# A change to a kernel

A Trainium2 kernel in raw Bass. Each change is traced through the code before it is run; then its result is given, and at the end why.

## The inputs

From the reference program:

~~~python
kernel_name = 'mk_prb_d2_jaxref_r8_e541f4'
~~~

The reference program's inputs, by name, type and shape:

~~~text
L0_attn_x: float32 [8, 512, 128]
L0_attn_ln_gamma: float32 [128]
L0_attn_ln_beta: float32 [128]
L0_attn_w_qkv: float32 [128, 384]
L0_attn_b_qkv: float32 [384]
L0_attn_w_out: float32 [128, 128]
L0_attn_b_out: float32 [128]
L0_ffn_wq: float32 [128, 128]
L0_ffn_wk: float32 [128, 128]
L0_ffn_wv: float32 [128, 128]
L0_ffn_wp: float32 [128, 128]
L0_ffn_wo: float32 [128, 128]
L0_ffn_ln1_g: float32 [128]
L0_ffn_ln1_b: float32 [128]
L0_ffn_ln2_g: float32 [128]
L0_ffn_ln2_b: float32 [128]
L0_ffn_sel_w: float32 [128, 32]
L0_ffn_keys: float32 [32, 128, 128]
L0_ffn_values: float32 [32, 128, 128]
L1_attn_Wqk: float32 [128, 128]
L1_attn_bqk: float32 [128]
L1_attn_gamma: float32 [2, 128]
L1_attn_beta: float32 [2, 128]
L1_attn_Wv: float32 [128, 128]
L1_attn_bv: float32 [128]
L1_attn_rel_emb: float32 [32, 1]
L1_ffn_ln_w: float32 [128]
L1_ffn_ln_b: float32 [128]
L1_ffn_router_w: float32 [128, 8]
L1_ffn_gate_w: float32 [8, 128, 256]
L1_ffn_up_w: float32 [8, 128, 256]
L1_ffn_down_w: float32 [8, 256, 128]
L1_ffn_sh_gate: float32 [128, 256]
L1_ffn_sh_up: float32 [128, 256]
L1_ffn_sh_down: float32 [256, 128]
~~~

## The kernel

This version passes the check below. Parts that the changes do not touch are left out, as marked.

~~~python
from contextlib import ExitStack
import numpy as np
import concourse.bass as bass
from concourse import mybir
ALU = mybir.AluOpType
ACT = mybir.ActivationFunctionType
AX = mybir.AxisListType
F32 = mybir.dt.float32
F32R = mybir.dt.float32r
U32 = mybir.dt.uint32
I32 = mybir.dt.int32
PE_ENGINE = mybir.EngineType.PE
SP_ENGINE = mybir.EngineType.SP
P = 128
TT = 4
T = P * TT
HD = 8
HG = 4
NG = 4
E0, TOPK = 32, 4
E1 = 8
EPS = 1e-5
MAX_BUCKETS, MAX_DISTANCE = 32, 128
SHIFTS = 7
ERF_P = 0.3275911
FAR = 1e15
ERF_A = (0.254829592, -0.284496736, 1.421413741, -1.453152027, 1.061405429)
KIND = (0, 0, 1, 0, 1, 0, 1, 1)
HEADS_OF = (0, 1, 0, 2, 1, 3, 2, 3)
GROUPS = 2 * NG
LAST_REL, LAST_PLAIN = 5, 7
PV = (5, 10, 13, 17)
TOKENS = 4096
CAP = TOKENS + P
ROW1 = P + 4
TILES0 = TOKENS * TOPK // P + E0
TILES1 = TOKENS // P + E1
SORT0, SORT1 = TILES0 // 4, TILES1 // 4
def attention_steps(rounds):
    slots = {}
    def put(slot, what, g, n=0):
        slots.setdefault(slot, []).append((what, g, n))
    for g in range(GROUPS * rounds):
        put(16 * g - 2, "shift", g)
    for g in range(GROUPS * rounds):
        for n in range(16):
            put(16 * g + n, "prob", g, n)
    for it in range(rounds):
        b = 128 * it
        for n in range(3):
            put(b - 54 + n, "stats", it, n)
        for n in range(4):
            put(b - 49 + n, "scale", it, n)
        for n in range(2):
            put(b - 45 + n, "sum", it, n)
        put(b - 42, "zT", it)
        put(b - 40, "proj", it, 0)
        put(b - 34, "proj", it, 1)
        put(b - 24, "v", it, 0)
        put(b + 10, "v", it, 1)
        r = b + 16 * LAST_REL
        put(r + 25, "onT", it, 0)
        put(r + 27, "out", it, 0)
        for n in range(3):
            put(r + 28 + n, "ln2_stats", it, n)
        for n in range(2):
            put(r + 32 + n, "ln2_scale", it, n)
        put(r + 36, "x2T", it)
        put(r + 38, "sel", it)
        for n, slot in enumerate((40, 42, 43, 45, 46, 47, 48)):
            put(r + slot, "top4", it, n)
        for n in range(TT * TOPK):
            put(r + 44 + n, "gated", it, n)
        put(r + 51, "rank", it)
        for n in range(3):
            put(r + 53 + n, "rows", it, n)
        for n in range(TT * TOPK):
            put(r + 62 + 4 * n, "scatter", it, n)
        put(b + 16 * LAST_PLAIN + 25, "onT", it, 1)
        put(b + 16 * LAST_PLAIN + 27, "out", it, 1)
    for g in range(GROUPS * rounds):
        put(16 * g - 27, "rep", g)
        put(16 * g - 27, "mask", g)
        for h in range(HG):
            if KIND[g % GROUPS] == 0:
                put(16 * g - 25 + 4 * h, "rot", g, h)
                put(16 * g - 23 + 4 * h, "rot_split", g, h)
        for m in range(16):
            put(16 * g - 20 + m, "max", g, m)
        for t in range(TT):
            put(16 * g + PV[t], "pv", g, t)
        put(16 * g + PV[3] + 1, "acc", g)
        put(16 * g + PV[3] + 5, "heads", g)
    return [step for slot in sorted(slots) for step in slots[slot]]
def layer1_steps(rounds):
    slots = {}
    for r in range(rounds):
        for n in range(TT * TOPK):
            slots.setdefault(30 * r - 30 + 3 * n // 2, []).append(("gather", r, n))
        for slot, what in ((0, "x1"), (3, "stats"), (7, "scale"), (9, "xfT"), (9, "xe"), (10, "resid"), (10, "xn1T"),
                           (12, "router"), (13, "top1"), (14, "qk"), (15, "v1l"), (16, "q1"), (17, "rank"), (17, "gate0"),
                           (18, "gate1"), (18, "xes"), (19, "rows"), (20, "sim"), (22, "up0"), (23, "up1"), (24, "lap0"),
                           (25, "down"), (25, "sign"), (32, "lap1"), (34, "lap2"), (37, "lap3"), (40, "attv"), (43, "fin")):
            slots.setdefault(30 * r + slot, []).append((what, r, 0))
        for n in range(TT):
            slots.setdefault(30 * r + 21 + n, []).append(("scatter", r, n))
    return [step for slot in sorted(slots) for step in slots[slot]]
def order_of(steps, names):
    return {step: i for i, step in enumerate(s for s in steps if s[0] in names)}
def build(nc, io, out):
    rounds = io["x"].shape[0]
    steps = attention_steps(rounds)
    steps1 = layer1_steps(rounds)
    MISC = order_of(steps, ("zT", "v", "shift", "heads", "onT", "out", "x2T", "sel", "rank"))
    PAIR = order_of(steps, ("proj", "rep", "rot"))
    RING1 = order_of(steps, ("max",))
    RING2 = order_of(steps, ("prob",))
    NORM = order_of([s for s in steps if s[2] == 2], ("stats", "ln2_stats"))
    PROJ = order_of(steps, ("proj",))
    MISC1 = order_of(steps1, ("xfT", "router", "rank"))
    SIDE1 = order_of(steps1, ("xn1T", "v1l"))
    xs0 = nc.dram_tensor("xs0", (CAP * E0 + P, P), F32, kind="Internal").ap()
    ys0 = nc.dram_tensor("ys0", (TILES0 * P, P), F32, kind="Internal").ap()
    xs1 = nc.dram_tensor("xs1", (CAP * E1 + P, ROW1), F32, kind="Internal").ap()
    ys1 = nc.dram_tensor("ys1", (TOKENS + TILES1 * P, P), F32, kind="Internal").ap()
    ctx = ExitStack()
    with ctx:
        base = (nc.sbuf_base + 63) // 64 * 64
        cursor = [base]
        def at(name, shape, dt, where):
            return nc.alloc_sbuf_tensor_at(name, shape, dt, offset=where)
        def size(shape):
            return (int(np.prod(shape[1:])) * 4 + 31) // 32 * 32
        def sb(name, shape, dt=F32):
            t = at(name, shape, dt, cursor[0])
            cursor[0] += size(shape)
            return t
        def region(*layouts):
            start, end = cursor[0], cursor[0]
            got = []
            for layout in layouts:
                here = start
                for name, shape, dt in layout:
                    got.append(at(name, shape, dt, here))
                    here += size(shape)
                end = max(end, here)
            cursor[0] = end
            return got
        ident = sb("ident", [P, P])
        strip = sb("strip", [P, NG, 9, 32], F32R)
        headmask = sb("headmask", [P, HG])
        iota = sb("iota", [P, E0])
        room = sb("room", [P, E0])
        tri = sb("tri", [P, P])
        below = sb("below", [P, P])
        ones = sb("ones", [P, P])
        zeros = sb("zeros", [P, ROW1])
        pos_hi = sb("pos_hi", [P, T], F32R)
        pos_lo = sb("pos_lo", [P, T], F32R)
        cos_t = sb("cos_t", [P, T])
        sin_t = sb("sin_t", [P, T])
        biasl = sb("biasl", [P, T])
        w_att = sb("w_att", [P, 2, 3 * P])
        w_o = sb("w_o", [P, 2, P])
        w_l1 = sb("w_l1", [P, 2, P])
        w_sel = sb("w_sel", [P, E0])
        w_rt = sb("w_rt", [P, E1])
        wpu = sb("wpu", [P, 4 * HG, 192], F32R)
        cols = sb("cols", [P, 24])
        rows = sb("rows", [P, 7, P])
        neghalf = sb("neghalf", [P, 2 * TT])
        vext = sb("vext", [P, 2, TT, 4 * HG, 16])
        acc_all = sb("acc_all", [P, rounds, TT, P])
        slots0 = sb("slots0", [P, rounds, TT * TOPK], I32)
        slotf = sb("slotf", [P, rounds, TT * TOPK])
        choice = sb("choice", [P, rounds, TT * TOPK])
        cums = sb("cums", [P, TT + 1, E0])
        cums1 = sb("cums1", [P, TT + 1, E1])
        stat = sb("stat", [P, TT, 6])
        mv = sb("mv", [P, TT, 2])
        var = sb("var", [P, 2 * TT])
        rstd = sb("rstd", [P, 2 * TT])
        tiles_i = sb("tiles_i", [P, TILES0], I32)
        tiles_f = sb("tiles_f", [P, TILES0])
        spare = sb("spare", [P, 1])
        pool_spare = sb("pool_spare", [P, 1])
        (u_hi, u_lo, probs, kmask, qrep, q_hi, q_lo, k_hi, k_lo, krep, negmax, rot_a, rot_b, o_sb, on_tm, out_tm,
         x_in, xn, z_tm, hT0, hT1, rden, src, x2_tm, xk, sg0, eqt, mask0, m8, i8, base0,
         _, prep_t, prep_e, pm_f, pos_f, onehot, relc, shift, colrows,
         keys, vals, gate_up, down_w, zin, xinT, h_tm, hT, y_tm, ends, past, width, expert_i,
         place_i, tail_i, count, moved, chosen, hop,
         yk, xn1, z1, xfT, xn1T, qkT, q1T, k1T, _, v1, lz, la, lt, lp, sgn, sg, hm, xe, xes, lg, m81, i81, mask1,
         base1, sc1, o1, zin1, xinT1, sg1, hm1, hmT1, y1_tm, ends1, past1, width1, expert1_i,
         place1_i, tail1_i, count1, slots1, choice1, slot1f, tokens1, apart1) = region(
            [("u_hi", [P, 2, HG, T], F32R), ("u_lo", [P, 2, HG, T], F32R),
             ("probs", [P, 8, T], F32), ("kmask", [P, 3 * HG, T], F32R), ("qrep", [P, 3, T], F32R),
             ("q_hi", [P, 2, T], F32R), ("q_lo", [P, 2, T], F32R), ("k_hi", [P, 2, T], F32R),
             ("k_lo", [P, 2, T], F32R), ("krep", [P, T], F32), ("negmax", [P, 2, TT, 32], F32),
             ("rot_a", [P, 2, T], F32), ("rot_b", [P, 2, T], F32), ("o_sb", [P, T], F32),
             ("on_tm", [P, 2, TT, P], F32), ("out_tm", [P, T], F32), ("x_in", [P, TT, P], F32),
             ("xn", [P, 2, TT, P], F32), ("z_tm", [P, TT, P], F32), ("hT0", [P, T], F32), ("hT1", [P, T], F32),
             ("rden", [P, TT, HG], F32), ("src", [P, TT, P], F32),
             ("x2_tm", [P, TT, P], F32), ("xk", [P, TT, TOPK, P], F32),
             ("sg0", [P, TT, E0], F32), ("eqt", [P, TT, TOPK, E0], F32), ("mask0", [P, TT, E0], F32),
             ("m8", [P, TT, 8], F32), ("i8", [P, TT, 8], U32), ("base0", [P, TT, E0], F32)],
            [("prep_place", [P, 8, T], F32), ("prep_t", [P, T + P], F32), ("prep_e", [P, T + P], F32),
             ("pm_f", [P, P], F32), ("pos_f", [P, T], F32), ("onehot", [MAX_BUCKETS, T + P], F32),
             ("relc", [MAX_BUCKETS, 1], F32), ("shift", [P, 2, SHIFTS], F32), ("colrows", [16, P], F32)],
            [("keys", [P, E0 * P], F32), ("vals", [P, E0 * P], F32), ("gate_up", [P, E1 + 1, 4 * P], F32),
             ("down_w", [P, E1 + 1, 2 * P], F32), ("zin", [P, 4, 4, P], F32), ("xinT", [P, 2, T], F32),
             ("h_tm", [P, 2, T], F32), ("hT", [P, 2, T], F32), ("y_tm", [P, 3, 4, P], F32),
             ("ends", [E0, 32], F32),
             ("past", [E0, TILES0], F32), ("width", [E0, 32], F32), ("expert_i", [1, TILES0], I32),
             ("place_i", [1, TILES0], I32), ("tail_i", [1, E0], I32), ("count", [E0, 32], F32), ("moved", [P, E0], F32), ("chosen", [P, TT * TOPK, E0], F32), ("hop", [P, TT * TOPK], F32)],
            [("yk", [P, 2, TT, TOPK, P], F32),
             ("xn1", [P, 2, TT, P], F32), ("z1", [P, TT, P], F32), ("xfT", [P, T], F32), ("xn1T", [P, T], F32),
             ("qkT", [P, T], F32), ("q1T", [P, T], F32), ("k1T", [P, T], F32),
             ("weights_place", [P, (E1 + 1) * 6 * P], F32), ("v1", [P, TT, P], F32),
             ("lz", [P, 10 * P], F32), ("la", [P, 10 * P], F32), ("lt", [P, 10 * P], F32), ("lp", [P, 10 * P], F32),
             ("sgn", [P, 10 * P], F32), ("sg", [P, 2, T], F32), ("hm", [P, 2, T], F32), ("xe", [P, TT, P], F32),
             ("xes", [P, TT, ROW1], F32), ("lg", [P, TT, E1], F32), ("m81", [P, TT, 8], F32), ("i81", [P, TT, 8], U32),
             ("mask1", [P, TT, E1], F32), ("base1", [P, TT, E1], F32),
             ("sc1", [P, TT], F32), ("o1", [P, T], F32),
             ("zin1", [P, 3, 4, ROW1], F32), ("xinT1", [P, 2, T], F32), ("sg1", [P, 4, 2 * P], F32),
             ("hm1", [P, 2, 4, 2 * P], F32), ("hmT1", [P, 2, 2 * T], F32), ("y1_tm", [P, 2, 4, P], F32),
             ("ends1", [E1, 32], F32), ("past1", [E1, TILES1], F32),
             ("width1", [E1, 32], F32), ("expert1_i", [1, TILES1], I32), ("place1_i", [1, TILES1], I32),
             ("tail1_i", [1, E1], I32),
             ("count1", [E1, 32], F32),
             ("slots1", [P, TT], I32), ("choice1", [P, TT], F32), ("slot1f", [P, TT], F32), ("tokens1", [P, TILES1], I32), ("apart1", [P, 4], F32)])
        assert cursor[0] <= nc.sbuf_usable_end, (cursor[0], nc.sbuf_usable_end)
        def bank(name, shape):
            return ctx.enter_context(nc.psum_tensor(name, shape, F32))
        ring1 = bank("ring1", [P, 2, T])
        ring2 = bank("ring2", [P, 2, T])
        acc = bank("acc", [P, T])
        pair = bank("pair", [P, 2, T])
        misc = bank("misc", [P, T])
        def sem(name):
            return ctx.enter_context(nc.semaphore(name))
        w_loaded = sem("w_loaded")
        act_prep = sem("act_prep")
        dve_prep = sem("dve_prep")
        pe_prep = sem("pe_prep")
        pool_prep = sem("pool_prep")
        dve_step = sem("dve_step")
        act_step = sem("act_step")
        pool_step = sem("pool_step")
        prep_done = sem("prep_done")
        x_loaded = sem("x_loaded")
        x_used = sem("x_used")
        var_ready = sem("var_ready")
        rstd_ready = sem("rstd_ready")
        z_ready = sem("z_ready")
        misc_full = sem("misc_full")
        misc_free = sem("misc_free")
        pair_full = sem("pair_full")
        pair_free = sem("pair_free")
        ring1_full = sem("ring1_full")
        ring1_free = sem("ring1_free")
        ring2_full = sem("ring2_full")
        ring2_free = sem("ring2_free")
# ... lines 263 to 341 left out
        ENGINES = 5
        def col(c):
            return cols[:, c:c + 1]
        def tiles(ap):
            return ap.rearrange("p (t c) -> p t c", t=TT)
        def flat(ap):
            return ap.rearrange("p t c -> p (t c)")
        def rel(g):
            return KIND[g % GROUPS] == 0
        def rel_count(g):
            return g // GROUPS * NG + HEADS_OF[g % GROUPS]
        def u_of(g):
            return HEADS_OF[g % GROUPS] % 2
        LAP = [0, 4 * P, 7 * P, 9 * P, 10 * P]
        LAP_STD = (0.25 * np.pi) ** 0.5 * 2 ** 0.5
        LAP_MU = 0.5 ** 0.5
        def gate_turn(r, j):
            return 3 * r + j
        def up_turn(r, j):
            return 6 * r + j
        SP_LOADS = ((pos_f[:, :], io["pos"]), (onehot[:, :], io["onehot"]), (cos_t[:, :], io["cos"]),
# ... lines 363 to 367 left out
        ACT_LOADS = ((ident[:, :], io["eye"]), (pm_f[:, :], io["wp"]), (headmask[:, :], io["headmask"]),
# ... lines 369 to 379 left out
        N_LOADS = C_Z + len(SP_LOADS) + len(ACT_LOADS)
        block = ctx.enter_context(nc.Block())
        @block.sync
        def _(sp):
# ... lines 384 to 394 left out
            for it in range(rounds):
                if it:
                    sp.wait_ge(x_used, it)
                sp.dma_start(x_in[:, :, :], io["x"][it].rearrange("(t p) c -> p t c", p=P)).then_inc(x_loaded, 16)
            sp.wait_ge(ring2_free, RING2["prob", GROUPS * (rounds - 1) + LAST_REL, 15] + 1)
            sp.dma_start(keys[:, :].rearrange("d (e s) -> d e s", e=E0), io["keys"].rearrange("e d s -> d e s"))\
                .then_inc(experts_loaded, 16)
# ... lines 402 to 405 left out
            def zero_tails(n_e, tail_t, sorted_rows, width, total, count):
                sp.wait_ge(tail_ready, count)
                for e in range(0, n_e, 4):
                    tails = nc.values_load_multi_w_load_instructions(
                        tail_t[0:1, e:e + 4], [SP_ENGINE], min_val=0, max_val=CAP * n_e - P,
                        skip_runtime_bounds_check_because="an expert has at most all tokens")[1]
                    for j in range(4):
                        sp.dma_start(sorted_rows[bass.ds(tails[j], P), :], zeros[:, 0:width]).then_inc(zeroed, 16)
                sp.wait_ge(zeroed, total * 16)
# ... lines 415 to 417 left out
            def load_rows(s):
                places = nc.values_load_multi_w_load_instructions(
                    place_i[0:1, 4 * s:4 * s + 4], [SP_ENGINE], min_val=0, max_val=CAP * E0,
                    skip_runtime_bounds_check_because="the row is cut off at the tile of zeros")[1]
                for j in range(4):
                    sp.dma_start(zin[:, s % 4, j, :], xs0[bass.ds(places[j], P), :]).then_inc(zin_full[s % 4], 16)
            def store_rows(s):
                sp.dma_start(ys0[4 * P * s:4 * P * (s + 1), :].rearrange("(j p) c -> p j c", p=P), y_tm[:, s % 3, :, :])\
                    .then_inc(y_stored[s % 3], 16)
# ... lines 427 to 444 left out
            def load_rows1(s):
                places = nc.values_load_multi_w_load_instructions(
                    place1_i[0:1, 4 * s:4 * s + 4], [SP_ENGINE], min_val=0, max_val=CAP * E1,
                    skip_runtime_bounds_check_because="the row is cut off at the tile of zeros")[1]
                for j in range(4):
                    sp.dma_start(zin1[:, s % 3, j, :], xs1[bass.ds(places[j], P), :]).then_inc(zin1_full[s % 3], 16)
# ... lines 451 to 471 left out
            def after(ins):
                done[0] += 1
                ins.then_inc(pool_step, 1)
                pool.wait_ge(pool_step, done[0])
            def settle():
                pool.tensor_tensor(pool_spare[:, :], neghalf[:, 0:1], neghalf[:, 0:1], ALU.add)
# ... lines 478 to 492 left out
            def power(n, width):
                pool.wait_ge(var_ready, n + 1)
                pool.tensor_tensor(rstd[:, 0:width], var[:, 0:width], neghalf[:, 0:width], ALU.pow)\
                    .then_inc(rstd_ready, 1)
# ... lines 497 to 580 left out
            def after(ins):
                done[0] += 1
                ins.then_inc(act_step, 1)
                act.wait_ge(act_step, done[0])
# ... lines 585 to 723 left out
        def _(pe):
# ... lines 725 to 738 left out
            def misc_turn(step):
                if MISC[step]:
                    pe.wait_ge(misc_free, MISC[step])
            def transposed(step, src_tm):
                misc_turn(step)
                for t in range(TT):
                    ins = pe.transpose(misc[:, t * P:(t + 1) * P], src_tm[:, t * P:(t + 1) * P], ident[:, :])
                ins.then_inc(misc_full, 1)
            def token_major(step, lhs, rhs, width):
                misc_turn(step)
                for t in range(TT):
                    ins = pe.matmul(misc[:, t * width:(t + 1) * width], lhs[:, t * P:(t + 1) * P], rhs,
                                    start=True, stop=True)
                ins.then_inc(misc_full, 1)
            def pair_turn(step):
                if PAIR[step]:
                    pe.wait_ge(pair_free, PAIR[step])
            for step in steps:
# ... lines 757 to 769 left out
                elif what == "rep":
                    pair_turn(step)
                    pe.wait_ge(pair_free, PAIR["proj", g // GROUPS, KIND[g % GROUPS]] + 1)
                    gl, a = HEADS_OF[g % GROUPS], KIND[g % GROUPS]
                    pe.matmul(pair[:, 0, :], strip[:, gl, 0:4, :], q_hi[:, a, :], start=True, stop=False)
                    pe.matmul(pair[:, 0, :], strip[:, gl, 2:6, :], q_lo[:, a, :], start=False, stop=True)
# ... lines 776 to 778 left out
                elif what == "rot":
                    pair_turn(step)
                    pe.wait_ge(pair_free, PAIR["rep", g, 0] + 1)
                    head = HEADS_OF[g % GROUPS] * HG + n
                    q = qrep[0:96, g % 3, :]
                    pe.matmul(pair[:, 0, :], wpu[0:96, head, 0:P], q, start=True, stop=True)
# ... lines 785 to 825 left out
                elif what == "pv":
                    pe.wait_ge(ring2_free, RING2["prob", g, HG * n + HG - 1] + 1)
                    if n == 0:
                        pe.wait_ge(misc_free, MISC["v", g // GROUPS, KIND[g % GROUPS]] + 1)
                        if g:
                            pe.wait_ge(acc_free, g)
                    for h in range(HG):
                        ins = pe.matmul(acc[32 * h:32 * h + 16, :],
                                        vext[:, KIND[g % GROUPS], n, HG * HEADS_OF[g % GROUPS] + h, :],
                                        probs[:, (g * 16 + HG * n + h) % 8, :], start=n == 0, stop=n == TT - 1)
                    ins.then_inc(pv_done, 1)
# ... lines 837 to 913 left out
            def misc1_turn(what, r):
                if MISC1[what, r, 0]:
                    pe.wait_ge(misc1_free, MISC1[what, r, 0])
            def side1_turn(what, r):
                if SIDE1[what, r, 0]:
                    pe.wait_ge(side1_free, SIDE1[what, r, 0])
# ... lines 920 to 1050 left out
        def _(dve):
            done = [0]
            def after(ins):
                done[0] += 1
                ins.then_inc(dve_step, 1)
                dve.wait_ge(dve_step, done[0])
            def settle():
                dve.memset(spare[:, :], 0.0)
# ... lines 1059 to 1075 left out
            def norm_scale(src_tm, dst_tm, c, tiles_of):
                for t in tiles_of:
                    ins = dve.tensor_scalar(dst_tm[:, t, :], src_tm[:, t, :], mv[:, t, 0:1], rstd[:, c + t:c + t + 1],
                                            ALU.subtract, ALU.mult)
                return ins
# ... lines 1081 to 1124 left out
            def misc_filled(step):
                dve.wait_ge(misc_full, MISC[step] + 1)
# ... lines 1127 to 1165 left out
            for step in steps:
# ... lines 1167 to 1225 left out
                elif what == "heads":
                    misc_filled(step)
                    o = misc[:, :].rearrange("p (t h d) -> p t h d", t=TT, h=HG)
                    after(dve.reciprocal(rden[:, :, :], o[:, :, :, HD]))
                    gl = HEADS_OF[g % GROUPS]
                    dst = on_tm[:, KIND[g % GROUPS], :, 32 * gl:32 * gl + 32].rearrange("p t (h d) -> p t h d", h=HG)
                    dve.tensor_tensor(dst, o[:, :, :, 0:HD],
                                      rden[:, :, :].unsqueeze(3).to_broadcast([P, TT, HG, HD]), ALU.mult)\
# ... lines 1234 to 1451 left out
_INS = {"x": "L0_attn_x", "ga": "L0_attn_ln_gamma", "ba": "L0_attn_ln_beta", "w_qkv": "L0_attn_w_qkv",
# ... lines 1453 to 1484 left out
def kernel(**inputs):
    import concourse.bacc as _bacc
    from concourse.bass_utils import run_bass_kernel_spmd as _run
    nc = _bacc.Bacc("TRN2", target_bir_lowering=False, num_devices=1)
    arrays = {short: np.ascontiguousarray(inputs[name]) for short, name in _INS.items()}
    arrays.update({name: np.ascontiguousarray(a, dtype=np.float32) for name, a in _tables().items()})
    io = {name: nc.dram_tensor(f"in_{name}", a.shape, F32, kind="ExternalInput").ap() for name, a in arrays.items()}
    out = nc.dram_tensor("out_0", arrays["x"].shape, F32, kind="ExternalOutput").ap()
    build(nc, io, out)
    r = _run(nc, [{f"in_{name}": a for name, a in arrays.items()}], core_ids=[0])
    return r.results[0]["out_0"]
~~~

## The check

Each version is built for the chip and then run in the instruction-level simulator with its race detector on. The run must end, and the outputs must be finite and agree with the reference within bounds. A version can fail by a data race, a semaphore race, a deadlock, NaN or inf, wrong values, a read of memory that it has not written, or a refusal by the build. The simulator fills memory that was never written with NaN and refuses most reads of bytes that still belong to an earlier tile.

## Change 1, to the kernel above

~~~diff
--- before.py
+++ after.py
@@ -25,10 +25,10 @@
 ERF_P = 0.3275911
 FAR = 1e15
 ERF_A = (0.254829592, -0.284496736, 1.421413741, -1.453152027, 1.061405429)
-KIND = (0, 0, 1, 0, 1, 0, 1, 1)
-HEADS_OF = (0, 1, 0, 2, 1, 3, 2, 3)
+KIND = (0, 1, 0, 1, 0, 1, 0, 1)
+HEADS_OF = (0, 0, 1, 1, 2, 2, 3, 3)
 GROUPS = 2 * NG
-LAST_REL, LAST_PLAIN = 5, 7
+LAST_REL, LAST_PLAIN = 6, 7
 PV = (5, 10, 13, 17)
 TOKENS = 4096
 CAP = TOKENS + P
~~~

### Trace

1. Hunk, line 1: `KIND` changes to (0,1,0,1,0,1,0,1). It selects halves of `vext`, `q_hi`, `k_hi` and `on_tm`, and decides which groups run `rot`.
Line 2: `HEADS_OF` changes to (0,0,1,1,2,2,3,3). It selects the strip, the weights, the u slot and the destination columns.
Line 3: `LAST_REL` goes from 5 to 6. It moves `onT` 0 through `scatter` 16 slots later, and the SP wait before the `keys` load. No shape or semaphore is added.

2. Do the tables agree with each other? Kind 0 sits at g = 0,2,4,6 with heads 0,1,2,3, and kind 1 sits at g = 1,3,5,7 with heads 0,1,2,3. Every (kind, head) pair occurs once. The last kind 0 group is 6 and the last kind 1 group is 7, so both constants match. `rel_count(g)` gives 0,1,2,3 for g = 0,2,4,6 and 4 for g = 8, which is right.

3. Can the two u slots clash? `u_of` gives 0,1,0,1 for g = 0,2,4,6. Slot 0 is next filled for g=4, with `rot` from 64-25=39, while `prob` of g=0 ends at 15. For g=8, `rot` starts at 103 and `prob` of g=4 ends at 79. The spacing is wider than before, and it closes.

4. Is kind 1 ready for g=1? `proj` 1 is at -34 and `rep` of g=1 at -11, behind `pe.wait_ge(pair_free, PAIR["proj", ...] + 1)`. `v` 1 is at slot 10 and the first `pv` of g=1 at 21, which waits for `MISC["v", 0, 1] + 1`. Both close.

5. Are q and k of kind 0 overwritten early by the next round? `proj` 0 of round 1 is at 128-40=88. The last `rep` of kind 0 is g=6, slot 96-27=69, and `mask` has the same slot. For kind 1, `rep` of g=7 is at 85 and `proj` 1 at 94, as before. The order of those steps holds; the evacuation bodies are left out.

6. Is `on_tm` complete when read? `heads` of g=6 is at 96+22=118 and `onT` 0 at 96+25=121. The next kind 0 `heads`, g=8, is at 150. For kind 1, 134 comes before 137, and g=9 writes at 166. It closes.

7. Do the later stages collide? `ln2_stats` moves to 124..126; stats of round 1 are at 74..76 and of round 2 at 202..204, so the `NORM` order is unchanged. `x2T` is at 132, `sel` at 134, `onT` 1 at 137. Scatter runs 158..218, and the next round's starts at 286. No overlap of order appears.

8. Is `vext` kind 0 still free when refilled? The allocation is `vext = sb("vext", [P, 2, TT, 4 * HG, 16])`: one half per kind, with no round index. `put(b - 24, "v", it, 0)` puts `v` of round 1 at 104. `PV` puts the last kind 0 group's reads at 16g+5, +10, +13, +17.
Before: g=5, slots 85, 90, 93, 97, all ahead of 104.
After: g=6, slots 101, 106, 109, 113. Three of the four fall behind 104.
A middle trip, round 4 to 5, gives 616 against 613, 618, 621, 625. The last refill, for round rounds-1, has the same offsets; there is no refill after the last round.

9. What orders them? PE issues `v` of round 1 into `misc` and increments `misc_full`; another engine then writes `vext[:, 0]`. The Trainium skill's page "TensorE: Matmul & The Clock Gate" says matmuls start and end in program order, so in the old order `misc_full` of `v` already proves that the matmuls of g=5 are over. In the new order it proves only tile 0 of g=6. Tiles 1..3 read `vext[:, 0, n, 8 + h, :]`, heads 8..11, after the refill may begin. The printed `pv` waits (`ring2_free`, `acc_free`, and `misc_free` for `MISC["v", 0, 0] + 1`) are already met by round 0's `v` and do not separate old from new.

10. Could a wait in the evacuation, which is left out, prevent it? A wait for `pv_done` of g=6 (28) would need tile 3 at slot 113. PE first meets `shift` of g=7 at 112-2=110; it is in `MISC`, and its turn needs `misc_free` from `v`. That would be a cycle: `v` evacuation on `pv`, `pv` behind `shift`, `shift` on `v` evacuation. So a guard would hang; without a guard, reads and writes are unordered. The old order needed no such guard, by step 9.

11. Is the `keys` load safe? It waits for `prob` of group LAST_REL, tile 15, now g=6, the last reader of the u buffers. It closes.

12. Weighing: step 8 leaves no correct schedule. The likelier form is an unguarded overwrite of `vext` kind 0 while PE reads it, reported as a race before values are compared. A hidden guard would turn it into a deadlock, the second possibility. The forecast is a data race in round 0 to 1.

Verdict before the run: it fails with a data race (chance of passing: 4 in 100).

### Result

The version failed with a data race.

~~~text
RaceCondition: Single-core race (core 0)
WRITE(vext_72) without proper synchronization with prior op READ(vext_72) which is PE instruction #737, but this WRITE is only synchronized with PE instructions through #726.
Prior Instruction I-10185 :  PE Matmult wait:S[ring2_free]>=104 out=[dt.float32@acc_set:[[512, 16], [1, 512]]] in=[dt.float32@probs_89_set+2048:[[4096, 128], [1, 512]], dt.float32@vext_72_set+448:[[2048, 128], [1, 16]]] start_tensor_calc=False stop_tensor_calc=False tile_size=(128, 32) tile_position=(0, 0) 
Current Instruction I-23599 : DVE TensorCopy wait:S[misc_full]>=18 out=[dt.float32@vext_72_set:[[2048, 128], [16, 64], [1, 8]]] in=[dt.float32@misc_set:[[512, 128], [1, 512]]]  update:S[misc_free]++1
~~~

## Trying a fix

Steps 8 and 9 found this. PE #737 reads `vext` at +448 = 256 + 12·16: tile 1, head 12 (not 8) of g=6; `ring2_free` 104 = 6·16+8. The DVE refill is ordered only through #726. `v` 0 must follow tile 3 at 113; moving its slot keeps the new tables.

~~~diff
--- before.py
+++ after.py
@@ -57,5 +57,5 @@
         put(b - 40, "proj", it, 0)
         put(b - 34, "proj", it, 1)
-        put(b - 24, "v", it, 0)
+        put(b - 14, "v", it, 0)
         put(b + 10, "v", it, 1)
         r = b + 16 * LAST_REL
~~~

Round 1's `v` 0 moves from 104 to 114, behind all `pv` of g=6, so its `misc_full` proves those reads over. It precedes the next round's first `pv` at 133. `MISC` is rebuilt from the new order, with `shift` at 110 ahead and `heads` at 118 behind. The main risk is a left-out wait tied to the old order, or a second fault from the later `LAST_REL` stages. Chance of passing: 85 in 100.

The patched version passed the check.

The run confirms that the later slot clears the race and that no second fault follows in the check; the patched version was not run on a chip. The patch cures the fault: the refill now stands behind all four reads of g=6. It gives up ten slots of the lead of `v` 0 and keeps every line of the change.

## Why change 1 failed

The deciding rule is the tensor engine page's: matmuls complete in program order. The semaphore raised by `v` therefore vouches only for PE reads placed before it, and DVE waits for nothing later. In the passing kernel g=5 was the last kind 0 group, with slots 85 to 97, so program order protected the half. A chip could be harmed: its engines are independent, and nothing holds the copy back from data still to be read (not run).

The trace in hindsight. The forecast was right. Steps 8 and 9 decided it, and the message names the predicted pair.
Step 9, "heads 8..11": g=6 has `HEADS_OF` 3, so the heads are 12..15.
Step 9, "already met by round 0's `v`": this holds only for the `misc_free` wait. `ring2_free` waits for the group's own `prob` steps, as the 104 in the message shows, and `acc_free` counts up to g. Neither orders the refill after the reads, so the finding stands.
Step 3, "The spacing is wider than before": true for g=0 to g=4 (was g=0 to g=3), but across the round it shrinks, g=3 to g=8 becoming g=4 to g=8. The slots still close.
Step 10 guessed at the evacuation that is left out. The message shows a DVE copy waiting only on `misc_full`, so the doubt about a hidden guard is settled; its hang was not run.
Step 5 left evacuation bodies unseen; the patched version passed with that order.

To carry over. When a change reorders groups in a hand-written schedule, recompute the last read of each buffer without a round index against its next refill slot. Here the refill relied on PE program order, so every old read had to stand before the matmul whose semaphore releases the overwrite.
